# A change to a kernel

A Trainium2 kernel in Tile for eight cores. Each change is traced through the code before it is run; then its result is given, and at the end why.

## The inputs

From the reference program:

~~~python
kernel_name = 'mk_recurrent_d1_jaxref_r8_e7a584'
_drawn_inputs = setup_float32
def setup_float32(seed: int=0):
    np.random.seed(seed)
    _w = jnp.asarray
    def _L0_attn_setup():
        import jax, jax.numpy as jnp
        import numpy as np
        DIM = 512
        N_HEADS = 32
        HEAD_DIM = DIM // N_HEADS
        key = jax.random.key(0)
        k0, k1, k2, k3, k4 = jax.random.split(key, 5)
        B, T = (2, 256)
        x = jax.random.normal(k0, (B, T, DIM), dtype=jnp.float32)
        s = 1.0 / np.sqrt(DIM)
        wq = jax.random.normal(k1, (DIM, DIM), dtype=jnp.float32) * s
        wk = jax.random.normal(k2, (DIM, HEAD_DIM), dtype=jnp.float32) * s
        wv = jax.random.normal(k3, (DIM, HEAD_DIM), dtype=jnp.float32) * s
        wo = jax.random.normal(k4, (DIM, DIM), dtype=jnp.float32) * s
        return {'x': x, 'wq': wq, 'wk': wk, 'wv': wv, 'wo': wo}
    _L0_attn_in = _L0_attn_setup()
    def _L0_ffn_setup():
        import jax, jax.numpy as jnp
        import numpy as np
        THRESHOLD = 3.0
        def _ste_quant_rows(a):
            scale = jnp.max(jnp.abs(a), axis=-1, keepdims=True) / 127.0
            scale = jnp.maximum(scale, 1e-08)
            q = jnp.clip(jnp.round(a / scale), -127.0, 127.0) * scale
            return a + jax.lax.stop_gradient(q - a)
        def _linear8bit(x, W, b):
            col_max = jnp.max(jnp.abs(x), axis=tuple(range(x.ndim - 1)))
            outlier = col_max > THRESHOLD
            x_in = jnp.where(outlier, 0.0, x)
            x_out = jnp.where(outlier, x, 0.0)
            y = _ste_quant_rows(x_in) @ _ste_quant_rows(W).T
            y = y + x_out @ W.T + b
            return y
        key = jax.random.key(0)
        k1, k2, k3, k4, k5 = jax.random.split(key, 5)
        dim1, dim2 = (512, 2048)
        x = jax.random.normal(k1, (4, 256, dim1), dtype=jnp.float32)
        W1 = jax.random.normal(k2, (dim2, dim1), dtype=jnp.float32) * 0.02
        b1 = jax.random.normal(k3, (dim2,), dtype=jnp.float32) * 0.01
        W2 = jax.random.normal(k4, (dim1, dim2), dtype=jnp.float32) * 0.02
        b2 = jax.random.normal(k5, (dim1,), dtype=jnp.float32) * 0.01
        return {'x': x, 'W1': W1, 'b1': b1, 'W2': W2, 'b2': b2}
    _L0_ffn_in = _L0_ffn_setup()
    _d = {'L0_attn_x': _L0_attn_in['x'], 'L0_attn_wq': _L0_attn_in['wq'], 'L0_attn_wk': _L0_attn_in['wk'], 'L0_attn_wv': _L0_attn_in['wv'], 'L0_attn_wo': _L0_attn_in['wo'], 'L0_ffn_W1': _L0_ffn_in['W1'], 'L0_ffn_b1': _L0_ffn_in['b1'], 'L0_ffn_W2': _L0_ffn_in['W2'], 'L0_ffn_b2': _L0_ffn_in['b2']}
    _x0 = _d['L0_attn_x']
    _d['L0_attn_x'] = jax.random.normal(jax.random.fold_in(jax.random.key(0), 1), (4, 512, 512), dtype=_x0.dtype)
    del _x0
    return _d
def setup_float32(seed=0):
    import zlib
    import numpy as np
    out = dict(_drawn_inputs(seed))
    spreads = {}
    factors = {'L0_ffn_b1': 64.0, 'L0_ffn_b2': 62.185}
    for name, (base, spread) in spreads.items():
        noise = np.random.default_rng([zlib.crc32(name.encode()), seed]).standard_normal(out[name].shape)
        drawn = base * np.exp(spread * noise) if base else spread * noise
        out[name] = jnp.asarray(drawn.astype(out[name].dtype))
    for name, factor in factors.items():
        out[name] = (out[name] * factor).astype(out[name].dtype)
    return out
def setup_inputs():
    return {k: jnp.asarray(v).astype(jnp.bfloat16) for k, v in setup_float32(0).items()}
~~~

## The kernel

This version passes the check below.

~~~python
from concourse import mybir
import concourse.bass as bass
from concourse.libnrt import ArmIdentity
from concourse.replica_groups import get_cc_xor_peer_info
ACT = mybir.ActivationFunctionType
OP = mybir.AluOpType
AX = mybir.AxisListType
BF = mybir.dt.bfloat16
F32 = mybir.dt.float32
I16 = mybir.dt.int16
MAGIC = 12582912.0
G8 = [list(range(8))]
def input_shard_spec():
    return {
        "L0_attn_x": (("core_a", "core_b"), None, None),
        "L0_ffn_W1": (("core_a", "core_b", "hbm"), None),
        "L0_ffn_W2": (("core_a", "core_b", "hbm"), None),
    }
def arrivals(arm):
    return sum(get_cc_xor_peer_info(arm.logical + r, r, node_id_4=arm.node_id_4).peer_dma_mask.bit_count()
               for r in range(1, 8))
def kernel(tc, ins, outs):
    nc = tc.nc
    x_d = ins["L0_attn_x"][:, :, :]
    wq_d = ins["L0_attn_wq"][:, :]
    wk_d = ins["L0_attn_wk"][:, :]
    wv_d = ins["L0_attn_wv"][:, :]
    wo_d = ins["L0_attn_wo"][:, :]
    w1_d = ins["L0_ffn_W1"][:, :]
    b1_d = ins["L0_ffn_b1"]
    w2_d = ins["L0_ffn_W2"][:, :]
    b2_d = ins["L0_ffn_b2"]
    out_d = outs[0][:, :, :]
    pid = nc.partition_id()
    par = pid % 2
    E = mybir.EngineType
    with (
        tc.sbuf_pool(name="const", bufs=1) as cp,
        tc.sbuf_pool(name="work", bufs=1) as wp,
        tc.sbuf_pool(name="attn", bufs=2) as ap,
        tc.sbuf_pool(name="prob", bufs=8) as pp,
        tc.psum_pool(name="psS", bufs=2) as psS,
        tc.psum_pool(name="psO", bufs=1) as psO,
        tc.psum_pool(name="psM", bufs=2) as psM,
    ):
        xsrc = x_d.rearrange("o (h j s) c -> (o j) h s c", h=2, s=2)
        xt = wp.tile([128, 2, 2, 512], BF, name="xt")
        for h in range(2):
            nc.sync.dma_start(out=xt[:, h], in_=xsrc[:, h])
        w1 = wp.tile([128, 2, 512], BF, name="w1")
        nc.sync.dma_start(out=w1[:], in_=w1_d.rearrange("(t p) c -> p t c", p=128))
        wq = wp.tile([128, 4, 512], BF, name="wq")
        nc.sync.dma_start(out=wq[:], in_=wq_d.rearrange("(t p) d -> p t d", p=128))
        wkv = wp.tile([128, 4, 2, 16], BF, name="wkv")
        nc.sync.dma_start(out=wkv[:, :, 0], in_=wk_d.rearrange("(t p) d -> p t d", p=128))
        nc.sync.dma_start(out=wkv[:, :, 1], in_=wv_d.rearrange("(t p) d -> p t d", p=128))
        w2 = wp.tile([128, 1024], BF, name="w2")
        nc.sync.dma_start(out=w2[:], in_=w2_d.rearrange("o (h i) -> (o h) i", h=2))
        b1n = cp.tile([16, 128], BF, name="b1n")
        wo = wp.tile([128, 4, 512], BF, name="wo")
        b2bc = cp.tile([128, 512], BF, name="b2bc")
        cm1 = wp.tile([128, 4], F32, name="cm1")
        cm1a = wp.tile([128, 8, 4], F32, name="cm1a")
        cm2 = wp.tile([128, 16], F32, name="cm2")
        cm2a = wp.tile([128, 8, 16], F32, name="cm2a")
        w1s = [wp.tile([128, 4, 128], BF, name=f"w1s{i}") for i in range(2)]
        w1a = [wp.tile([128, 8, 4, 128], BF, name=f"w1a{i}") for i in range(2)]
        w2s = wp.tile([128, 64, 16], BF, name="w2s")
        w2a = wp.tile([128, 8, 64, 16], BF, name="w2a")
        oa = [wp.tile([128, 8, 512], BF, name=f"oa{i}") for i in range(2)]
        shared = [cm1a[:], cm2a[:], w1a[0][:], w1a[1][:], w2a[:], oa[0][:], oa[1][:]]
        with (
            tc.collective(replica_groups=G8, shared_outs=shared, sems=8) as cc,
            tc.manual_schedule(engines={E.PE, E.DVE, E.Activation, E.Pool}),
        ):
            def gather(i, dst, src, pat):
                inc = cc.remote_dma_broadcast_einops(dst, src, remote_sem=cc.sems[i], repeat=pat)
                cc.wait_inc(cc.sems[i], inc, acquire=[dst])
            eps = cp.tile([128, 1], F32, name="eps")
            nc.vector.memset(eps[:], 1e-5)
            one1 = cp.tile([1, 1], F32, name="one1")
            nc.vector.memset(one1[:], 1.0)
            mhalf = cp.tile([128, 2], F32, name="mhalf")
            nc.vector.memset(mhalf[:], -0.5)
            zz = cp.tile([128, 512], BF, name="zz")
            nc.gpsimd.memset(zz[:].bitcast(F32), 0.0)
            pwarm = psS.tile([128, 512], F32, name="pwarm", tag="s")
            def keep_warm(n):
                for _ in range(n):
                    nc.tensor.matmul(pwarm[:], lhsT=zz[:, 0:128], rhs=zz[:], start=True, stop=True)
            nc.sync.dma_start(out=b1n[:], in_=b1_d.rearrange("(i p) -> i p", p=128))
            nc.sync.dma_start(out=wo[:], in_=wo_d.rearrange("(t p) d -> p t d", p=128))
            nc.sync.dma_start(out=b2bc[:], in_=b2_d[None, :].to_broadcast([128, 512]))
            warm = cp.tile([128, 1], F32, name="warm")
            nc.scalar.activation(warm[:], eps[:], ACT.Sqrt)
            idf = cp.tile([128, 128], F32, name="idf")
            nc.gpsimd.memset(idf[:], 0.0)
            nc.gpsimd.affine_select(out=idf[:], in_=idf[:], compare_op=OP.not_equal, fill=1.0, base=0,
                                    pattern=[[-1, 128]], channel_multiplier=1)
            wkp = wp.tile([128, 4, 4, 32], BF, name="wkp")
            nc.vector.memset(wkp[:], 0.0)
            vz = wp.tile([128, 4, 48], BF, name="vz")
            nc.vector.memset(vz[:], 0.0)
            idb = cp.tile([128, 128], BF, name="idb")
            nidb = cp.tile([128, 128], BF, name="nidb")
            nc.vector.tensor_copy(idb[:], idf[:])
            nc.vector.tensor_scalar(out=nidb[:], in0=idf[:], scalar1=-1.0, scalar2=None, op0=OP.mult)
            mk2 = cp.tile([128, 2, 64], BF, name="mk2")
            nc.gpsimd.memset(mk2[:], 1.0)
            for par_v in range(2):
                nc.gpsimd.affine_select(out=mk2[0:64, par_v], in_=mk2[0:64, par_v], compare_op=OP.is_ge, fill=0.0,
                                        base=0, pattern=[[1, 64]], channel_multiplier=-1)
                nc.gpsimd.affine_select(out=mk2[64:128, par_v], in_=mk2[64:128, par_v], compare_op=OP.is_ge, fill=0.0,
                                        base=par_v - 1, pattern=[[1, 64]], channel_multiplier=-1)
            mk = cp.tile([128, 64], BF, name="mk")
            oz = cp.tile([128, 64], BF, name="oz")
            nc.gpsimd.memset(oz[:], 0.0)
            nc.gpsimd.memset(oz[:, 31:32], 1.0)
            oz0 = cp.tile([128, 32], BF, name="oz0")
            nc.gpsimd.memset(oz0[:], 1.0)
            nc.gpsimd.memset(oz0[:, 1:8], 0.0)
            wqp = wp.tile([128, 4, 8, 4, 32], BF, name="wqp")
            nc.gpsimd.memset(wqp[:].bitcast(F32), 0.0)
            sel = cp.tile([128, 4, 4, 2, 16], BF, name="sel")
            r16 = cp.tile([128, 1], F32, name="r16")
            nc.gpsimd.memset(r16[:], 0.0)
            for i in range(4):
                nc.gpsimd.affine_select(out=r16[:], in_=r16[:], compare_op=OP.not_equal, fill=1.0, base=-16 - 32 * i,
                                        pattern=[[0, 1]], channel_multiplier=1)
            xn = wp.tile([128, 2, 2, 512], BF, name="xn")
            xT = wp.tile([128, 4, 4, 2, 64], BF, name="xT")
            def own(ct):
                return xT[:, ct, :, 0, :]
            tps = {}
            def tokens(s, h):
                return xt[:, h, bass.ds(par if s == 0 else 1 - par, 1), :].rearrange("p s c -> p (s c)")
            def stats(s, h, mv):
                st = wp.tile([128, 6], F32, name=f"st{s}{h}")
                nc.vector.bn_stats(out=st[:], in_=tokens(s, h))
                nc.vector.bn_aggr(out=mv, in_=st[:])
            def transposes(s, h):
                tp = psM.tile([128, 4, 128], BF, name="tp", tag="m")
                tps[s, h] = tp
                for ct in range(4):
                    nc.tensor.transpose(tp[:, ct], xn[:, s, h, ct * 128:(ct + 1) * 128], idb[:])
            def untranspose(s, h):
                nc.scalar.copy(xT[:, :, 2 * h:2 * h + 2, s, :], tps[s, h][:].rearrange("p c (b j) -> p c b j", b=2))
            def row_scale(mx, n, tag):
                sc = wp.tile([n, mx.shape[1]], F32, name=f"sc{tag}")
                iv = wp.tile([n, mx.shape[1]], F32, name=f"iv{tag}")
                nc.vector.tensor_scalar(out=sc[:], in0=mx, scalar1=1.0 / 127.0, scalar2=1e-8, op0=OP.mult, op1=OP.max)
                nc.vector.reciprocal(iv[:], sc[:])
                return sc, iv
            def quant(eng, dst, src, sc, iv, tag, width):
                y = wp.tile([128, width], F32, name=f"y{tag}", tag=f"y{width}")
                eng.tensor_scalar(out=y[:], in0=src, scalar1=iv, scalar2=MAGIC, op0=OP.mult, op1=OP.add)
                eng.tensor_scalar(out=dst, in0=y[:], scalar1=-MAGIC, scalar2=sc, op0=OP.add, op1=OP.mult)
            w1T = wp.tile([128, 2, 4, 128], BF, name="w1T")
            mxw1 = [wp.tile([128, 1], F32, name=f"mxw1{t}") for t in range(2)]
            mv0 = [wp.tile([128, 2], F32, name=f"mv0{h}") for h in range(2)]
            rs0 = [wp.tile([128, 1], F32, name=f"rs0{h}") for h in range(2)]
            q1 = wp.tile([128, 2, 512], BF, name="q1")
            yw1 = wp.tile([128, 2, 512], F32, name="yw1", tag="y4")
            kT = wp.tile([128, 4, 128], BF, name="kT")
            qT = wp.tile([128, 8, 256], BF, name="qT")
            def w1_max(t):
                nc.vector.tensor_reduce(out=mxw1[t][:], in_=w1[:, t], op=OP.max, axis=AX.X, apply_absolute_value=True)
            def normalise(h):
                nc.vector.reciprocal(rs0[h][:], rs0[h][:])
                nc.vector.tensor_scalar(out=xn[:, 0, h], in0=tokens(0, h), scalar1=mv0[h][:, 0:1], scalar2=rs0[h][:],
                                        op0=OP.subtract, op1=OP.mult)
            def w1_transposes(t):
                tp = psO.tile([128, 4, 128], BF, name="tpw", tag="od"[t])
                for ct in range(4):
                    nc.tensor.transpose(tp[:, ct], w1[:, t, ct * 128:(ct + 1) * 128], idb[:])
                return tp
            def w1_delta(t):
                pd = [psO.tile([128, 2, 128], F32, name="pd", tag=tag) for tag in "od"]
                for ct in range(4):
                    c = slice(ct * 128, (ct + 1) * 128)
                    o = pd[ct // 2][:, ct % 2]
                    nc.tensor.matmul(o, lhsT=q1[:, t, c], rhs=idb[:], start=True, stop=False)
                    nc.tensor.matmul(o, lhsT=w1[:, t, c], rhs=nidb[:], start=False, stop=True)
                return pd
            def w1_mix(t, pd):
                dw = wp.tile([128, 2, 128], BF, name=f"dw{t}")
                for ct in range(2):
                    nc.scalar.mul(dw[:, ct], pd[1][:, ct], non1[:, 2 + ct:3 + ct])
                    nc.vector.scalar_tensor_tensor(out=w1s[t][:, ct], in0=pd[0][:, ct], scalar=non1[:, ct:ct + 1],
                                                   in1=w1T[:, t, ct], op0=OP.mult, op1=OP.add)
                return dw
            def round1(eng, dst, src, iv):
                eng.tensor_scalar(out=dst, in0=src, scalar1=iv, scalar2=MAGIC, op0=OP.mult, op1=OP.add)
            def round2(eng, dst, src, sc):
                eng.tensor_scalar(out=dst, in0=src, scalar1=-MAGIC, scalar2=sc, op0=OP.add, op1=OP.mult)
            def q_weights(ct, e):
                src = wq[:, ct].rearrange("p (n e d) -> p n e d", e=2, d=16)[:, :, e]
                (nc.scalar.copy if e else nc.gpsimd.tensor_copy)(
                    wqp[:, ct, 4 * e:4 * e + 4, :, 0:16].rearrange("p g i d -> p (g i) d"), src)
            pqs = {}
            def q_group(g2):
                if g2 == 0:
                    pqs[0] = pqs[1] = psS.tile([128, 2, 2, 256], F32, name="pq", tag="s")
                elif g2 > 1:
                    pqs[g2] = psM.tile([128, 2, 256], F32, name="pq", tag="m")
                for k in range(2):
                    for ct in range(4):
                        o = pqs[g2][:, k] if g2 > 1 else pqs[g2][:, k, g2]
                        nc.tensor.matmul(o, lhsT=wqp[:, ct, 4 * k + g2].rearrange("p i d -> p (i d)"),
                                         rhs=own(ct), start=ct == 0, stop=ct == 3)
            def q_copy(n):
                d = qT[:].rearrange("p (k g) t -> p k g t", k=2)
                nc.scalar.copy(d[:, :, n] if n > 1 else d[:, :, 0:2], pqs[n][:])
            keep_warm(6)
            for h in range(2):
                stats(0, h, mv0[h][:])
                nc.scalar.activation(rs0[h][:], mv0[h][:, 1:2], ACT.Sqrt, bias=eps[:])
            nc.scalar.activation(warm[:], eps[:], ACT.Exp)
            for h in range(2):
                normalise(h)
                transposes(0, h)
                keep_warm(2)
            tpw = [w1_transposes(0)]
            tpw.append(w1_transposes(1))
            cmh = wp.tile([128, 2, 4], F32, name="cmh")
            nc.vector.tensor_reduce(out=cmh[:, 0], in_=tps[0, 0][:], op=OP.max, axis=AX.X, apply_absolute_value=True)
            untranspose(0, 0)
            nc.vector.tensor_reduce(out=cmh[:, 1], in_=tps[0, 1][:], op=OP.max, axis=AX.X, apply_absolute_value=True)
            untranspose(0, 1)
            nc.vector.tensor_tensor(cm1[:], cmh[:, 0], cmh[:, 1], op=OP.max)
            for ct in range(4):
                q_weights(ct, 0)
            gather(0, cm1a[:], cm1[:], "R p f -> S p R f")
            w1_max(0)
            scw10, ivw10 = row_scale(mxw1[0][:], 128, "w10")
            mv1 = wp.tile([128, 2, 2], F32, name="mv1")
            rs1 = wp.tile([128, 2], F32, name="rs1")
            nm1 = wp.tile([128, 2], F32, name="nm1")
            for h in range(2):
                stats(1, h, mv1[:, h])
            nc.vector.tensor_scalar(out=rs1[:], in0=mv1[:, :, 1], scalar1=1e-5, scalar2=None, op0=OP.add)
            round1(nc.gpsimd, yw1[:, 0], w1[:, 0], ivw10[:])
            round2(nc.gpsimd, q1[:, 0], yw1[:, 0], scw10[:])
            nc.gpsimd.tensor_tensor(rs1[:], rs1[:], mhalf[:], op=OP.pow)
            nc.scalar.copy(w1T[:, 0], tpw[0][:])
            for ct in range(4):
                q_weights(ct, 1)
            b1T = wp.tile([128, 16], F32, name="b1T")
            pb1 = psS.tile([128, 16], BF, name="pb1", tag="s")
            nc.tensor.transpose(pb1[:], b1n[:], idb[0:16, 0:16])
            nc.scalar.copy(b1T[:], pb1[:])
            pqn = psS.tile([128, 2, 512], F32, name="pqn", tag="s")
            for t in range(2):
                for ct in range(4):
                    for b in range(2):
                        nc.tensor.matmul(pqn[64 * b:64 * b + 64, t], lhsT=own(ct)[:, 2 * t + b], rhs=wq[:, ct],
                                         start=ct == 0, stop=ct == 3, tile_position=(0, 64 * b))
            n2 = wp.tile([128, 2, 4], F32, name="n2")
            for t in range(2):
                qs = ap.tile([128, 512], F32, name="qs", tag="y")
                nc.scalar.activation(qs[:], pqn[:, t], ACT.Square, accum_out=n2[:, 0, t:t + 1])
            nc.scalar.copy(w1T[:, 1], tpw[1][:])
            q_group(0)
            pd1 = [w1_delta(0)]
            q_group(1)
            def masks(cma, n, tag):
                cg = wp.tile([128, n], F32, name=f"cg{tag}")
                non = wp.tile([128, n], F32, name=f"non{tag}")
                keep = wp.tile([128, n], I16, name=f"keep{tag}")
                nc.vector.tensor_reduce(out=cg[:], in_=cma[:].rearrange("p r f -> p f r"), op=OP.max, axis=AX.X)
                nc.vector.tensor_scalar(out=non[:], in0=cg[:], scalar1=3.0, scalar2=None, op0=OP.is_le)
                nc.vector.tensor_scalar(out=keep[:], in0=cg[:], scalar1=3.0, scalar2=32767.0, op0=OP.is_le, op1=OP.mult)
                return cg, non, keep
            def tokens_max(m, tag):
                tp = psM.tile([128, 2, 128], BF, name="tp", tag="m")
                mx = wp.tile([128, 2], F32, name=f"mx{tag}")
                for t in range(2):
                    nc.tensor.transpose(tp[:, t], m[:, t * 128:(t + 1) * 128], idb[:])
                return tp, mx
            _, non1, keep1 = masks(cm1a, 4, "1")
            nc.vector.scalar_tensor_tensor(out=nm1[:], in0=mv1[:, :, 0], scalar=-1.0, in1=rs1[:], op0=OP.mult, op1=OP.mult)
            nc.scalar.activation(xn[:, 1, 0], tokens(1, 0), ACT.Identity, scale=rs1[:, 0:1], bias=nm1[:, 0:1])
            nc.gpsimd.tensor_scalar(out=xn[:, 1, 1], in0=tokens(1, 1), scalar1=rs1[:, 1:2], scalar2=nm1[:, 1:2],
                                    op0=OP.mult, op1=OP.add)
            for ct in range(4):
                nc.gpsimd.tensor_copy(wkp[:, ct, :, 0:16], wkv[:, ct, 0].unsqueeze(1).to_broadcast([128, 4, 16]))
            transposes(1, 0)
            untranspose(1, 0)
            transposes(1, 1)
            untranspose(1, 1)
            m1 = wp.tile([128, 4, 256], BF, name="m1")
            for ct in range(4):
                nc.vector.tensor_scalar(out=m1[:, ct].rearrange("p (a b) -> p a b", a=4).bitcast(I16),
                                        in0=own(ct).bitcast(I16), scalar1=keep1[:, ct:ct + 1],
                                        scalar2=None, op0=OP.bitwise_and)
            for k in (2, 1):
                nc.vector.tensor_tensor(m1[:, 0:k], m1[:, 0:k], m1[:, k:2 * k], op=OP.max)
            tpx, mxx = tokens_max(m1[:, 0], "x")
            dw = w1_mix(0, pd1[0])
            nc.vector.tensor_reduce(out=mxx[:], in_=tpx[:], op=OP.max, axis=AX.X)
            sc1, iv1 = row_scale(mxx[:], 128, "x")
            nc.vector.tensor_tensor(w1s[0][:, 2:4], dw[:], w1T[:, 0, 2:4], op=OP.add)
            gather(1, w1a[0][:], w1s[0][:], "R p a b -> S p R a b")
            qx = wp.tile([128, 2, 512], BF, name="qx")
            yx = [wp.tile([128, 512], F32, name=f"yx{h}") for h in range(2)]
            xq = wp.tile([128, 4, 256], BF, name="xq")
            for h in range(2):
                round1(nc.vector, yx[h][:], xn[:, 0, h], iv1[:, h:h + 1])
            for h in range(2):
                round2(nc.vector, qx[:, h], yx[h][:], sc1[:, h:h + 1])
            pk = psM.tile([128, 512], F32, name="pk", tag="m")
            for ct in range(4):
                nc.tensor.matmul(pk[:], lhsT=wkp[:, ct].rearrange("p i d -> p (i d)"),
                                 rhs=xT[:, ct].rearrange("p b s j -> p (b s j)"), start=ct == 0, stop=ct == 3)
            nc.scalar.activation(kT[:].rearrange("p b k -> p (b k)"), pk[:], ACT.Identity, bias=r16[:])
            pv = psM.tile([128, 4, 2, 16], F32, name="pv", tag="m")
            for kb in range(4):
                for ct in range(4):
                    nc.tensor.matmul(pv[:, kb].rearrange("p a d -> p (a d)"), lhsT=xT[:, ct, kb].rearrange("p s j -> p (s j)"),
                                     rhs=wkv[:, ct].rearrange("p a d -> p (a d)"), start=ct == 0, stop=ct == 3)
            nc.scalar.copy(vz[:, :, 16:32], pv[:, :, 1])
            ks = wp.tile([128, 4, 16], F32, name="ks")
            nc.scalar.activation(ks[:], pv[:, :, 0], ACT.Square)
            q_copy(0)
            nc.vector.tensor_copy(n2[:, 0, 2:4], n2[:, 0, 0:2])
            nc.vector.tensor_reduce(out=n2[:, 1], in_=ks[:], op=OP.add, axis=AX.X)
            nm = wp.tile([128, 2], F32, name="nm")
            nc.vector.tensor_reduce(out=nm[:], in_=n2[:], op=OP.max, axis=AX.X)
            w1_max(1)
            scw11, ivw11 = row_scale(mxw1[1][:], 128, "w11")
            round1(nc.gpsimd, yw1[:, 1], w1[:, 1], ivw11[:])
            round2(nc.gpsimd, q1[:, 1], yw1[:, 1], scw11[:])
            pdx = [psM.tile([128, 2, 256], F32, name="pdx0", tag="m"), psO.tile([128, 2, 256], F32, name="pdx1", tag="o")]
            for h in range(2):
                for ct in range(4):
                    c = slice(ct * 128, (ct + 1) * 128)
                    o = pdx[ct // 2][:, ct % 2, h * 128:(h + 1) * 128]
                    nc.tensor.matmul(o, lhsT=qx[:, h, c], rhs=idb[:], start=True, stop=False)
                    nc.tensor.matmul(o, lhsT=xn[:, 0, h, c], rhs=nidb[:], start=False, stop=True)
            q_group(2)
            pn = psO.tile([1, 2, 128], F32, name="pn", tag="d")
            for k in range(2):
                nc.tensor.transpose(pn[:, k], nm[:, k:k + 1], idf[:])
            q_group(3)
            dx = wp.tile([128, 2, 256], BF, name="dx")
            for ct in range(2):
                nc.scalar.mul(dx[:, ct], pdx[1][:, ct], non1[:, 2 + ct:3 + ct])
                nc.vector.scalar_tensor_tensor(out=xq[:, ct].rearrange("p (a b) -> p a b", a=4),
                                               in0=pdx[0][:, ct].rearrange("p (a b) -> p a b", a=4),
                                               scalar=non1[:, ct:ct + 1], in1=own(ct), op0=OP.mult, op1=OP.add)
            nc.vector.tensor_tensor(xq[:, 2:4].rearrange("p c (a b) -> p c a b", a=4),
                                    dx[:].rearrange("p c (a b) -> p c a b", a=4), xT[:, 2:4, :, 0, :], op=OP.add)
            big = wp.tile([1, 2], F32, name="big")
            nc.vector.tensor_reduce(out=big[:], in_=pn[:], op=OP.max, axis=AX.X)
            nc.vector.tensor_tensor(big[:, 0:1], big[:, 0:1], big[:, 1:2], op=OP.mult)
            safe = wp.tile([1, 1], mybir.dt.int32, name="safe")
            nc.vector.tensor_scalar(out=safe[:], in0=big[:, 0:1], scalar1=16.0 * 60.0 ** 2, scalar2=None, op0=OP.is_le)
            q_copy(2)
            q_copy(3)
            pd1.append(w1_delta(1))
            dw = w1_mix(1, pd1[1])
            nc.vector.tensor_tensor(w1s[1][:, 2:4], dw[:], w1T[:, 1, 2:4], op=OP.add)
            nc.vector.tensor_copy(mk[:], mk2[:, bass.ds(par, 1), :].rearrange("p s q -> p (s q)"))
            def shift():
                am = wp.tile([128, 2, 4, 2, 64], F32, name="am", tag="m2")
                am1 = wp.tile([128, 2, 2, 4, 64], BF, name="am1", tag="y4")
                nc.gpsimd.memset(am[:], 0.0)
                nc.gpsimd.memset(am1[:], 0.0)
                for t in range(2):
                    nc.gpsimd.affine_select(out=am[:, t, :, 0], in_=am[:, t, :, 0], compare_op=OP.is_ge, fill=-1e38,
                                            base=128 * t, pattern=[[-64, 4], [-1, 64]], channel_multiplier=1)
                    for v in range(2):
                        nc.gpsimd.affine_select(out=am1[:, v, t], in_=am1[:, v, t], compare_op=OP.is_ge, fill=-1e38,
                                                base=128 * t + v - 1, pattern=[[-64, 4], [-1, 64]], channel_multiplier=1)
                    nc.vector.tensor_copy(am[:, t, :, 1], am1[:, bass.ds(par, 1), t].rearrange("p v b j -> p (v b) j"))
                sh = wp.tile([128, 2, 4, 32], BF, name="sh")
                nc.vector.memset(sh[:], 0.0)
                mr = wp.tile([128, 2, 4], F32, name="mr")
                for g in range(8):
                    for t in range(2):
                        for i in range(4):
                            r0 = 32 * i
                            sr = psS.tile([128, 512], F32, name="sr", tag="s")
                            nc.tensor.matmul(sr[:], lhsT=qT[r0:r0 + 17, g, 128 * t:128 * t + 128],
                                             rhs=kT[r0:r0 + 17].rearrange("p b k -> p (b k)"),
                                             start=True, stop=True, tile_position=(r0, 0))
                            sm = ap.tile([128, 512], F32, name="sm", tag="y")
                            nc.vector.tensor_tensor(sm[:], sr[:], am[:, t].rearrange("p b s j -> p (b s j)"), op=OP.add)
                            nc.vector.tensor_reduce(out=mr[:, t, i:i + 1], in_=sm[:], op=OP.max, axis=AX.X)
                    nc.vector.tensor_scalar(out=sh[:, :, :, 16], in0=mr[:], scalar1=-1.0, scalar2=None, op0=OP.mult)
                    st_ = psS.tile([128, 2, 128], BF, name="st_", tag="s")
                    for t in range(2):
                        nc.tensor.transpose(st_[:, t], sh[:, t].rearrange("p i d -> p (i d)"), idb[:])
                    nc.vector.tensor_tensor(qT[:, g], qT[:, g], st_[:].rearrange("p t q -> p (t q)"), op=OP.add)
            hT = wp.tile([128, 16, 256], BF, name="hT")
            phs = {}
            def ffn1(t, rp):
                ffn1_mm(t, rp)
                ffn1_out(t, rp)
            def ffn1_mm(t, rp):
                pool, tag = {2: (psO, "o"), 3: (psO, "d")}.get(t * 4 + rp, (psM, "m"))
                ph = phs[t, rp] = pool.tile([128, 2, 256], F32, name="ph", tag=tag)
                for k in range(2):
                    for ct in range(4):
                        nc.tensor.matmul(ph[:, k], lhsT=w1a[t][:, rp * 2 + k, ct], rhs=xq[:, ct], start=ct == 0, stop=ct == 3)
            def ffn1_out(t, rp):
                ph = phs[t, rp]
                i0 = rp * 4 + t
                for k in range(2):
                    i = i0 + 2 * k
                    if rp % 2:
                        nc.vector.tensor_scalar(out=hT[:, i], in0=ph[:, k], scalar1=b1T[:, i:i + 1], scalar2=None, op0=OP.add)
                    else:
                        nc.scalar.activation(hT[:, i], ph[:, k], ACT.Identity, bias=b1T[:, i:i + 1])
                nc.vector.tensor_reduce(out=cm2[:, i0:i0 + 3:2], in_=hT[:, i0:i0 + 3:2], op=OP.max, axis=AX.X,
                                        apply_absolute_value=True)
            nc.gpsimd.memset(sel[:], 0.0)
            for G in range(4):
                nc.gpsimd.affine_select(out=sel[:, G], in_=sel[:, G], compare_op=OP.not_equal, fill=1.0, base=-G,
                                        pattern=[[-32, 4], [-4, 2], [0, 16]], channel_multiplier=1)
            aT = wp.tile([128, 4, 256], BF, name="aT")
            first = ((0, 64), (0, 0, 0, 64))
            start = ((0, 128), (0, 128, 256, 384))
            nums, dens, probs = {}, {}, {}
            def score(half, G, e, u, kT, qT):
                es = (0, 1) if half == 0 else (e,)
                w = 192 if half == 0 else 448
                s_ = psS.tile([128, 2, 512], F32, name="s", tag="s")
                p = probs[half, G, e, u] = pp.tile([128, 2, len(es), w], BF, name="p", tag=f"p{half}")
                for n, e_ in enumerate(es):
                    for kb in range(len(first[half])):
                        f, c = first[half][kb], n * w + start[half][kb]
                        for v in range(2):
                            r0 = 32 * (2 * u + v)
                            nc.tensor.matmul(s_[:, v, c:c + 128 - f], lhsT=kT[r0:r0 + 17, kb],
                                             rhs=qT[r0:r0 + 17, e_ * 4 + G, 128 * half + f:128 * half + 128],
                                             start=True, stop=True, tile_position=(r0, 0))
                nc.scalar.activation(p[:].rearrange("p v e n -> p v (e n)"), s_[:, :, 0:len(es) * w], ACT.Exp, scale=0.25)
                eng = nc.vector if half == 0 and u else nc.gpsimd
                if half == 0:
                    d = p[:].rearrange("p v e (x q) -> p (v e) x q", q=64)[:, :, 0:3:2, :]
                    m = mk[:].unsqueeze(1).unsqueeze(1).to_broadcast([128, 4, 2, 64])
                else:
                    d = p[:, :, 0].rearrange("p v (x q) -> p v x q", q=64)[:, :, 4:7:2, :]
                    m = mk[:].unsqueeze(1).unsqueeze(1).to_broadcast([128, 2, 2, 64])
                eng.tensor_tensor(d, d, m, op=OP.mult)
            def values(half, G, es):
                if G == 0 and 0 in es:
                    nums[half] = psO.tile([128, 4, 128], F32, name="num", tag="o")
                    dens[half] = psO.tile([128, 128], F32, name="den", tag="d")
                num, den, nkb = nums[half], dens[half], len(first[half])
                for nd in range(2):
                    for e in es:
                        g = e * 4 + G
                        for kb in range(nkb):
                            f, c = first[half][kb], start[half][kb]
                            for i in range(4):
                                u, v = divmod(i, 2)
                                if half == 0:
                                    rhs = probs[0, G, 0, u][:, v, e, c:c + 128 - f]
                                else:
                                    rhs = probs[1, G, e, u][:, v, 0, c:c + 128 - f]
                                beg, end = G == 0 and e == 0 and kb == 0, G == 3 and e == 1 and kb == nkb - 1
                                if nd == 0:
                                    o, lhs = num[32 * i:32 * i + 32, G, f:128], vz[:, kb, 16 - 16 * e:48 - 16 * e]
                                else:
                                    o, lhs = den[32 * i:32 * i + 32, f:128], oz[:, 31 - g:63 - g] if g else oz0[:]
                                nc.tensor.matmul(o, lhsT=lhs, rhs=rhs, start=beg, stop=end, skip_group_check=True,
                                                 tile_position=(0, 32 * i))
            hd = {}
            def heads_copy(half):
                rd = ap.tile([128, 128], BF, name="rd", tag="rd")
                ns = ap.tile([128, 4, 128], F32, name="ns", tag="ns")
                nc.scalar.copy(ns[:], nums[half][:])
                ds = ap.tile([128, 128], F32, name="ds", tag="ds")
                nc.scalar.copy(ds[:], dens[half][:])
                hd[half] = ns, rd, ds
            def heads_recip(half):
                ns, rd, ds = hd[half]
                with nc.allow_low_precision("softmax weights are bf16"):
                    nc.vector.reciprocal(rd[:], ds[:])
            def heads(half):
                ns, rd, ds = hd[half]
                pb = psO.tile([128, 4, 128], F32, name="pb", tag="o")
                for G in range(4):
                    nc.tensor.matmul(pb[:, G], lhsT=sel[:, G].rearrange("p i e d -> p (i e d)"), rhs=rd[:],
                                     start=True, stop=True)
                nc.vector.tensor_tensor(aT[:, :, 128 * half:128 * half + 128], ns[:], pb[:], op=OP.mult)
            def sc0(G):
                for u in range(2):
                    score(0, G, 0, u, kT, qT)
            def sc1(G, e):
                for u in range(2):
                    score(1, G, e, u, kT, qT)
            def val(half, G):
                values(half, G, (0, 1))
            mxw2 = wp.tile([128, 1], F32, name="mxw2")
            q2 = wp.tile([128, 1024], BF, name="q2")
            w2T = wp.tile([128, 64, 16], BF, name="w2T")
            q2T = wp.tile([128, 64, 16], BF, name="q2T")
            mrow = wp.tile([1, 64], F32, name="mrow")
            mrow2 = wp.tile([1, 64, 2], F32, name="mrow2")
            w2x = {}
            def w2_max():
                nc.vector.tensor_reduce(out=mxw2[:], in_=w2[:], op=OP.max, axis=AX.X, apply_absolute_value=True)
            def w2_row():
                w2x["p"] = psO.tile([128, 2, 256], F32, name="prc", tag="d")
                pr = w2x["p"][0:1, 0, 0:128]
                nc.tensor.transpose(pr, mxw2[:], idf[:])
                nc.vector.tensor_reduce(out=mrow[:], in_=pr.rearrange("p (o h) -> p o h", h=2), op=OP.max, axis=AX.X)
                nc.vector.tensor_copy(mrow2[:], mrow[:].unsqueeze(2).to_broadcast([1, 64, 2]))
            def w2_quant():
                pc = w2x["p"][:, 1, 0:1]
                nc.tensor.matmul(pc, lhsT=mrow2[:].rearrange("p o h -> p (o h)"), rhs=one1[:], start=True, stop=True)
                sc, iv = row_scale(pc, 128, "w2")
                yw2 = wp.tile([128, 1024], F32, name="yw2", tag="y4")
                round1(nc.gpsimd, yw2[:], w2[:], iv[:])
                round2(nc.gpsimd, q2[:], yw2[:], sc[:])
            def w2_transposes(src, dst, f):
                tp = psS.tile([128, 8, 128], BF, name="tp", tag="s")
                for i in range(8):
                    nc.tensor.transpose(tp[:, i], src[:, i * 128:(i + 1) * 128], idb[:])
                nc.scalar.mul(dst[:].rearrange("p o (h i) -> p h i o", h=2), tp[:].rearrange("p i (o h) -> p h i o", h=2), f)
            w2_max()
            ffn1_mm(0, 0)
            safe_v = nc.values_load(safe[0:1, 0:1], engines=(E.PE, E.DVE, E.Pool), min_val=0, max_val=1)
            ffn1_out(0, 0)
            ffn1_mm(0, 1)
            with tc.If(safe_v == 0):
                shift()
            gather(2, w1a[1][:], w1s[1][:], "R p a b -> S p R a b")
            w2_row()
            ffn1_out(0, 1)
            sc0(0)
            ffn1_mm(0, 2)
            w2_quant()
            ffn1_out(0, 2)
            ffn1(0, 3)
            sc0(1)
            ffn1(1, 0)
            ffn1_mm(1, 1)
            sc0(2)
            ffn1_out(1, 1)
            w2_transposes(q2, q2T, 1.0)
            ffn1_mm(1, 2)
            sc0(3)
            ffn1_out(1, 2)
            ffn1(1, 3)
            gather(3, cm2a[:], cm2[:], "R p f -> S p R f")
            w2_transposes(w2, w2T, 2.0 ** -24)
            val(0, 0)
            val(0, 1)
            sc1(0, 0)
            val(0, 2)
            val(0, 3)
            heads_copy(0)
            heads_recip(0)
            sc1(0, 1)
            cg2, non2, keep2 = masks(cm2a, 16, "2")
            non2b = wp.tile([128, 16], BF, name="non2b")
            nc.vector.tensor_copy(non2b[:], non2[:])
            nc.vector.tensor_tensor(w2s[:], q2T[:], non2b[:].unsqueeze(1).to_broadcast([128, 64, 16]), op=OP.mult)
            nc.vector.tensor_tensor(w2s[:], w2s[:], w2T[:], op=OP.add)
            gather(4, w2a[:], w2s[:], "R p a b -> S p R a b")
            up2 = wp.tile([128, 16], F32, name="up2")
            nc.vector.tensor_scalar(out=up2[:], in0=non2[:], scalar1=1.0 - 2.0 ** 24, scalar2=2.0 ** 24, op0=OP.mult, op1=OP.add)
            hS = wp.tile([128, 16, 256], BF, name="hS")
            m2 = wp.tile([128, 16, 256], BF, name="m2", tag="m2")
            def h_masked(i):
                if i % 2:
                    nc.scalar.mul(hS[:, i], hT[:, i], up2[:, i:i + 1])
                else:
                    nc.gpsimd.tensor_scalar(out=hS[:, i], in0=hT[:, i], scalar1=up2[:, i:i + 1], scalar2=0.0,
                                            op0=OP.mult, op1=OP.add)
                nc.vector.tensor_scalar(out=m2[:, i].bitcast(I16), in0=hT[:, i].bitcast(I16), scalar1=keep2[:, i:i + 1],
                                        scalar2=None, op0=OP.bitwise_and)
            heads(0)
            for i in range(6):
                h_masked(i)
            sc1(1, 0)
            for i in range(6, 12):
                h_masked(i)
            sc1(1, 1)
            for i in range(12, 16):
                h_masked(i)
            val(1, 0)
            for k in (8, 4, 2, 1):
                nc.vector.tensor_tensor(m2[:, 0:k], m2[:, 0:k], m2[:, k:2 * k], op=OP.max)
            tph, mxh = tokens_max(m2[:, 0], "h")
            nc.vector.tensor_reduce(out=mxh[:], in_=tph[:], op=OP.max, axis=AX.X)
            sc2, iv2 = row_scale(mxh[:], 128, "h")
            bc = psM.tile([128, 256], F32, name="bc", tag="m")
            for t in range(2):
                nc.tensor.matmul(bc[:, t * 128:(t + 1) * 128], lhsT=iv2[:, t:t + 1].to_broadcast([128, 128]),
                                 rhs=idf[:], start=True, stop=True)
            hq = wp.tile([128, 2, 16, 128], BF, name="hq", tag="m2")
            py = []
            zh = {}
            def h_scale(n):
                t, i = zs[n]
                zh[n] = ap.tile([128, 4, 128], F32, name="zh", tag=f"zh{n % 2}")
                c = slice(t * 128, (t + 1) * 128)
                nc.vector.tensor_tensor(zh[n][:], hS[:, i:i + 4, c], bc[:, c].unsqueeze(1).to_broadcast([128, 4, 128]), op=OP.mult)
            def h_round(n):
                t, i = zs[n]
                y, o = zh[n][:].rearrange("p i j -> p (i j)"), hq[:, t, i:i + 4].rearrange("p i j -> p (i j)")
                if n in (1, 3, 5):
                    nc.gpsimd.tensor_scalar(out=y, in0=y, scalar1=1.0, scalar2=MAGIC, op0=OP.mult, op1=OP.add)
                    nc.gpsimd.tensor_scalar(out=o, in0=y, scalar1=-MAGIC, scalar2=1.0, op0=OP.add, op1=OP.mult)
                else:
                    nc.vector.tensor_scalar(out=o, in0=y, scalar1=MAGIC, scalar2=MAGIC, op0=OP.add, op1=OP.subtract)
            def ffn2(t, i, c=slice(0, 512)):
                for k in range(i, i + 4):
                    nc.tensor.matmul(py[t][:, c], lhsT=hq[:, t, k], rhs=w2a[:, c.start // 64:c.stop // 64, :, k],
                                     start=k == 0, stop=k == 15)
            zs = [(t, i) for t in range(2) for i in range(0, 16, 4)]
            od = out_d.rearrange("b (h j s) c -> j h b s c", h=2, s=2)
            rank = nc.sync.partition_id()
            us = {}
            pws = {}
            def gate(t, c):
                w = c.stop - c.start
                y = ap.tile([128, w], F32, name="y", tag="y")
                th = ap.tile([128, w], F32, name="th", tag="th")
                u = us[t, c.start] = ap.tile([128, w], BF, name="u", tag="u")
                nc.vector.scalar_tensor_tensor(out=y[:], in0=py[t][:, c], scalar=sc2[:, t:t + 1], in1=b2bc[:, c], op0=OP.mult, op1=OP.add)
                nc.scalar.activation(th[:], y[:], ACT.Tanh, scale=0.5)
                nc.vector.scalar_tensor_tensor(out=u[:], in0=th[:], scalar=1.0, in1=y[:], op0=OP.add, op1=OP.mult)
            def project(t):
                pws[t] = psS.tile([128, 512], F32, name="pw", tag="s")
                for G in range(4):
                    nc.tensor.matmul(pws[t][:], lhsT=aT[:, G, t * 128:(t + 1) * 128], rhs=wo[:, G], start=G == 0, stop=G == 3)
            def output(t, c, sem):
                u = us[t, c.start]
                nc.vector.scalar_tensor_tensor(out=u[:], in0=pws[t][:, c], scalar=0.5, in1=u[:], op0=OP.mult, op1=OP.mult)
                nc.vector.tensor_tensor(oa[t][:, 0, c], u[:], xt[:, t, bass.ds(par, 1), c].rearrange("p s c -> p (s c)"), op=OP.add)
                for arm in tc.SwitchCoreId([E.Pool], n=128):
                    r = arm.logical % 8
                    if r:
                        to = get_cc_xor_peer_info(arm.logical, r, node_id_4=arm.node_id_4)
                        cc.remote_dma(oa[t][:, r, c], oa[t][:, 0, c], remote_sem=cc.sems[sem], pid=to.peer_pid,
                                      routing_id=to.peer_routing_id, dma_engine_mask=to.peer_dma_mask)
                    else:
                        cc.wait_inc(cc.sems[sem], arrivals(arm), acquire=[oa[t][:, :, c]])
                with tc.If(rank == 0):
                    if c == full:
                        nc.sync.dma_start(out=od[:, t].rearrange("j b s c -> j b (s c)"),
                                          in_=oa[t][:].rearrange("j (b s) c -> j b (s c)", s=2))
                    else:
                        for p in range(2):
                            nc.sync.dma_start(out=od[:, t, :, p, c], in_=oa[t][:, p::2, c])
            def stay_warm(n):
                for _ in range(n):
                    nc.tensor.matmul(py[-1][:], lhsT=zz[:, 0:128], rhs=zz[:], start=True, stop=True)
            def z(n):
                if n < 7:
                    h_scale(n + 1)
                h_round(n)
            full, left, right = slice(0, 512), slice(0, 256), slice(256, 512)
            def out_bank(t):
                py.append(psM.tile([128, 512], F32, name=f"py{t}", tag="m"))
            h_scale(0)
            sc1(2, 0)
            out_bank(0)
            stay_warm(4)
            z(0)
            z(1)
            ffn2(*zs[0])
            sc1(2, 1)
            z(2)
            ffn2(*zs[1])
            val(1, 1)
            z(3)
            ffn2(*zs[2])
            z(4)
            sc1(3, 0)
            ffn2(*zs[3])
            out_bank(1)
            z(5)
            gate(0, full)
            sc1(3, 1)
            ffn2(*zs[4], left)
            val(1, 2)
            z(6)
            ffn2(*zs[5], left)
            project(0)
            z(7)
            ffn2(*zs[6], left)
            output(0, full, 5)
            val(1, 3)
            heads_copy(1)
            heads_recip(1)
            ffn2(*zs[7], left)
            heads(1)
            gate(1, left)
            project(1)
            for n in range(4, 8):
                ffn2(*zs[n], right)
            output(1, left, 6)
            gate(1, right)
            output(1, right, 7)
~~~

## The check

Each version is built for the chip and then run in the instruction-level simulator with its race detector on. The run must end, and the outputs must be finite and agree with the reference within bounds. A version can fail by a data race, a semaphore race, a deadlock, NaN or inf, wrong values, a read of memory that it has not written, or a refusal by the build. The simulator fills memory that was never written with NaN and refuses most reads of bytes that still belong to an earlier tile. Tile gives a tile its slot at its first write; tiles of one tag take their slots in the order in which the code first writes them, while other ready work may be reordered; a deadlock over slots is found when the kernel is built.

## Change 1, to the kernel above

~~~diff
--- before.py
+++ after.py
@@ -38,7 +38,7 @@
         tc.sbuf_pool(name="const", bufs=1) as cp,
         tc.sbuf_pool(name="work", bufs=1) as wp,
         tc.sbuf_pool(name="attn", bufs=2) as ap,
-        tc.sbuf_pool(name="prob", bufs=8) as pp,
+        tc.sbuf_pool(name="prob", bufs=14) as pp,
         tc.psum_pool(name="psS", bufs=2) as psS,
         tc.psum_pool(name="psO", bufs=1) as psO,
         tc.psum_pool(name="psM", bufs=2) as psM,
@@ -408,7 +408,7 @@
                 i0 = rp * 4 + t
                 for k in range(2):
                     i = i0 + 2 * k
-                    if rp % 2:
+                    if rp % 2 and (t, rp) != (1, 1):
                         nc.vector.tensor_scalar(out=hT[:, i], in0=ph[:, k], scalar1=b1T[:, i:i + 1], scalar2=None, op0=OP.add)
                     else:
                         nc.scalar.activation(hT[:, i], ph[:, k], ACT.Identity, bias=b1T[:, i:i + 1])
@@ -426,7 +426,7 @@
                 es = (0, 1) if half == 0 else (e,)
                 w = 192 if half == 0 else 448
                 s_ = psS.tile([128, 2, 512], F32, name="s", tag="s")
-                p = probs[half, G, e, u] = pp.tile([128, 2, len(es), w], BF, name="p", tag=f"p{half}")
+                p = probs[half, G, e, u] = pp.tile([128, 2, len(es), w], BF, name="p", tag="p")
                 for n, e_ in enumerate(es):
                     for kb in range(len(first[half])):
                         f, c = first[half][kb], n * w + start[half][kb]
@@ -521,7 +521,6 @@
                 for i in range(8):
                     nc.tensor.transpose(tp[:, i], src[:, i * 128:(i + 1) * 128], idb[:])
                 nc.scalar.mul(dst[:].rearrange("p o (h i) -> p h i o", h=2), tp[:].rearrange("p i (o h) -> p h i o", h=2), f)
-            w2_max()
             ffn1_mm(0, 0)
             safe_v = nc.values_load(safe[0:1, 0:1], engines=(E.PE, E.DVE, E.Pool), min_val=0, max_val=1)
             ffn1_out(0, 0)
@@ -529,29 +528,27 @@
             with tc.If(safe_v == 0):
                 shift()
             gather(2, w1a[1][:], w1s[1][:], "R p a b -> S p R a b")
-            w2_row()
             ffn1_out(0, 1)
             sc0(0)
-            ffn1_mm(0, 2)
-            w2_quant()
-            ffn1_out(0, 2)
+            ffn1(0, 2)
+            w2_max()
             ffn1(0, 3)
             sc0(1)
             ffn1(1, 0)
-            ffn1_mm(1, 1)
+            w2_row()
+            ffn1(1, 1)
+            w2_quant()
             sc0(2)
-            ffn1_out(1, 1)
-            w2_transposes(q2, q2T, 1.0)
-            ffn1_mm(1, 2)
-            sc0(3)
-            ffn1_out(1, 2)
+            ffn1(1, 2)
             ffn1(1, 3)
             gather(3, cm2a[:], cm2[:], "R p f -> S p R f")
-            w2_transposes(w2, w2T, 2.0 ** -24)
+            sc0(3)
+            w2_transposes(q2, q2T, 1.0)
             val(0, 0)
             val(0, 1)
+            w2_transposes(w2, w2T, 2.0 ** -24)
+            val(0, 2)
             sc1(0, 0)
-            val(0, 2)
             val(0, 3)
             heads_copy(0)
             heads_recip(0)
@@ -567,14 +564,13 @@
             hS = wp.tile([128, 16, 256], BF, name="hS")
             m2 = wp.tile([128, 16, 256], BF, name="m2", tag="m2")
             def h_masked(i):
-                if i % 2:
+                if i % 4 == 1:
                     nc.scalar.mul(hS[:, i], hT[:, i], up2[:, i:i + 1])
                 else:
                     nc.gpsimd.tensor_scalar(out=hS[:, i], in0=hT[:, i], scalar1=up2[:, i:i + 1], scalar2=0.0,
                                             op0=OP.mult, op1=OP.add)
                 nc.vector.tensor_scalar(out=m2[:, i].bitcast(I16), in0=hT[:, i].bitcast(I16), scalar1=keep2[:, i:i + 1],
                                         scalar2=None, op0=OP.bitwise_and)
-            heads(0)
             for i in range(6):
                 h_masked(i)
             sc1(1, 0)
@@ -583,7 +579,12 @@
             sc1(1, 1)
             for i in range(12, 16):
                 h_masked(i)
+            heads(0)
             val(1, 0)
+            sc1(2, 0)
+            jw = psM.tile([128, 512], F32, name="jw", tag="m")
+            for _ in range(4):
+                nc.tensor.matmul(jw[:], lhsT=zz[:, 0:128], rhs=zz[:], start=True, stop=True)
             for k in (8, 4, 2, 1):
                 nc.vector.tensor_tensor(m2[:, 0:k], m2[:, 0:k], m2[:, k:2 * k], op=OP.max)
             tph, mxh = tokens_max(m2[:, 0], "h")
@@ -604,11 +605,7 @@
             def h_round(n):
                 t, i = zs[n]
                 y, o = zh[n][:].rearrange("p i j -> p (i j)"), hq[:, t, i:i + 4].rearrange("p i j -> p (i j)")
-                if n in (1, 3, 5):
-                    nc.gpsimd.tensor_scalar(out=y, in0=y, scalar1=1.0, scalar2=MAGIC, op0=OP.mult, op1=OP.add)
-                    nc.gpsimd.tensor_scalar(out=o, in0=y, scalar1=-MAGIC, scalar2=1.0, op0=OP.add, op1=OP.mult)
-                else:
-                    nc.vector.tensor_scalar(out=o, in0=y, scalar1=MAGIC, scalar2=MAGIC, op0=OP.add, op1=OP.subtract)
+                nc.vector.tensor_scalar(out=o, in0=y, scalar1=MAGIC, scalar2=MAGIC, op0=OP.add, op1=OP.subtract)
             def ffn2(t, i, c=slice(0, 512)):
                 for k in range(i, i + 4):
                     nc.tensor.matmul(py[t][:, c], lhsT=hq[:, t, k], rhs=w2a[:, c.start // 64:c.stop // 64, :, k],
@@ -660,42 +657,43 @@
             def out_bank(t):
                 py.append(psM.tile([128, 512], F32, name=f"py{t}", tag="m"))
             h_scale(0)
-            sc1(2, 0)
+            sc1(2, 1)
             out_bank(0)
             stay_warm(4)
             z(0)
+            ffn2(*zs[0])
             z(1)
-            ffn2(*zs[0])
-            sc1(2, 1)
+            sc1(3, 0)
+            ffn2(*zs[1])
             z(2)
-            ffn2(*zs[1])
+            ffn2(*zs[2])
+            z(3)
+            sc1(3, 1)
+            ffn2(*zs[3])
+            z(4)
+            gate(0, full)
             val(1, 1)
-            z(3)
-            ffn2(*zs[2])
-            z(4)
-            sc1(3, 0)
-            ffn2(*zs[3])
             out_bank(1)
+            ffn2(*zs[4], left)
             z(5)
-            gate(0, full)
-            sc1(3, 1)
-            ffn2(*zs[4], left)
+            project(0)
+            ffn2(*zs[5], left)
+            z(6)
             val(1, 2)
-            z(6)
-            ffn2(*zs[5], left)
-            project(0)
+            ffn2(*zs[6], left)
             z(7)
-            ffn2(*zs[6], left)
             output(0, full, 5)
             val(1, 3)
             heads_copy(1)
             heads_recip(1)
             ffn2(*zs[7], left)
+            gate(1, left)
             heads(1)
-            gate(1, left)
+            ffn2(*zs[4], right)
+            ffn2(*zs[5], right)
             project(1)
-            for n in range(4, 8):
-                ffn2(*zs[n], right)
+            ffn2(*zs[6], right)
+            ffn2(*zs[7], right)
             output(1, left, 6)
             gate(1, right)
             output(1, right, 7)
~~~

### Trace

1. The hunks in order.
- `prob` pool: `bufs` 8 to 14. In `score` the tags `p0` and `p1` become one tag, `p`.
- `ffn1_out`: the `(1, 1)` tile moves from VectorE to ScalarE.
- `w2_max`, `w2_row`, `w2_quant`, both `w2_transposes`, `sc0(2)`, `sc0(3)`, `sc1(0, 0)` and `val(0, 2)` are reordered. This touches PSUM tags `s`, `o`, `d` and `m`.
- `h_masked`: i = 3, 7, 11, 15 move from ScalarE to GpSimd.
- `heads(0)` moves after the last `h_masked`, and `sc1(2, 0)` moves ahead of the max chain. A new PSUM tile `jw` (tag `m`) gets four matmuls.
- `h_round`: n = 1, 3, 5 move to VectorE.
- Tail: `sc1`, `ffn2`, `gate`, `val`, `project` and `heads(1)` are reordered. `gather` indices and semaphores 5, 6, 7 keep their order.

2. Space for `p`. A half-0 tile is 2·2·192·2 = 1536 B and a half-1 tile is 2·448·2 = 1792 B. Before: 8·1536 + 8·1792 = 26624 B. After: 14·1792 = 25088 B, so the pool shrinks.

3. Does the 14-slot ring ever need a slot that only later PE work frees? There are 24 tiles. Numbers 0-7 are `sc0(0..3)`, 8-9 `sc1(0,0)`, 10-11 `sc1(0,1)`, 12-13 `sc1(1,0)`, 14-15 `sc1(1,1)`, 16-17 `sc1(2,0)`, 18-19 `sc1(2,1)`, 20-21 `sc1(3,0)`, 22-23 `sc1(3,1)`. Tile 14 is the first that needs a release. By then `val(0,0)` to `val(0,3)` all stand earlier in the code, so eight slots are freed by earlier PE work. At `sc1(3,1)` the sixteen half-1 tiles are wanted. `val(1, 0)`, which reads both e for G = 0, already stands before `sc1(2, 0)`, so at most 12 are live. The fit holds although `val(1, 1)` now comes after `sc1(3, 1)`.

4. Mixed shapes in one slot: could stale bytes be read? The Exp writes the whole of `p`. Half 0 covers 2·192 = 384 columns of `s_`, made of 128 + 64 per e. Half 1 covers 128·3 + 64 = 448. All are written by the score matmuls first.

5. Tags `o` and `d`, one bank each. `ffn1(0, 2)` takes `o` and `ffn1(0, 3)` takes `d`. `w2_row`'s `prc` formerly took `d` before `ffn1(0, 3)`; now it takes it after, waiting on that tile's VectorE bias adds, which stand earlier on VectorE. `w2_quant` reads `pc` before `val(0, 0)` opens `den` in `d`. Writer of `mxw2` before its transpose: `w2_max()` follows `ffn1(0, 2)`, and `w2_row()` follows `ffn1(1, 0)`. The order is sound.

6. `q2` before `w2_transposes(q2, ...)`: `w2_quant` puts both roundings on GpSimd before `sc0(2)`'s masks, and the transposes come after `sc0(3)`. `yw2` in tag `y4` still follows `yw1` and `am1`. `q2T` and `w2T` are both written by ScalarE before the two `w2s` operations.

7. Can the new position of `sc0(3)` after `gather(3, ...)` close a cycle on GpSimd? The gather needs `cm2` from `ffn1_out(1, 3)`, rp = 3, on VectorE. VectorE's earlier work includes the u = 1 masks of `sc0(0..2)`, fed by earlier Exps, and `w2_quant`'s `row_scale`. None needs GpSimd work placed after the gather. All eight cores send before they wait. No cycle appears.

8. `heads(0)`: `pb` takes `o` after `nc.scalar.copy(ns[:], nums[half][:])`, and `val(1, 0)` opens `num` in `o` only after `pb` is read into `aT`. `den` in `d` follows the `ds` copy. `project(0)`, the first reader of `aT`, is far later.

9. Tag `m`, two slots. First-write order now: `ph(1,2)`, `ph(1,3)`, `jw`, `tph`, `bc`, `py0`, `py1`. `jw` is [128, 512] F32, one 2 KiB bank; its operands `zz` are set at the start. Its slot is free after its fourth matmul, since nothing reads it. `tph` waits on `ph(1,3)`'s bias adds; `bc` takes a slot after `jw`; `py0` takes one after `tensor_reduce` has read `tph`.

10. `py1` is the tight one. `bc` is read by `h_scale(7)`, called in `z(6)`, after the first `ffn2(*zs[4], left)`. VectorE reads `py0` in `gate(0, full)` before that, so `py1` gets `py0`'s slot. `gate(0, full)` reads `py0`, and it now stands right after `z(4)`, before `out_bank(1)` and `ffn2(*zs[4], left)`. Its inputs `ffn2(*zs[0])` to `ffn2(*zs[3])` are all issued before it. `stay_warm(4)` touches `py[-1]`, which is `py0` then, and k = 0 restarts with `start=True`. Closed by the placement of `gate(0, full)`.

11. Does each `ffn2` follow its `z`? The sequence is z0 f0, z1 f1, z2 f2, z3 f3, z4, f4, z5 f5, z6 f6, z7, f7: each chunk of `hq` is rounded first. `hq` reuses `m2`'s slot after `tokens_max` has transposed `m2[:, 0]`, before `h_scale(0)`.

12. Operands on new engines. `h_round` reads `y` (SBUF F32) and adds then subtracts MAGIC; the Trainium skill gives VectorE fp32 internal compute, so the rounding is the same as for n = 0. GpSimd `h_masked` reads `hT` and `up2`, both SBUF. ScalarE reading `ph` from PSUM with bias `b1T` is the form used for even rp.

13. Tag `s`: `project(0)` holds `pws[0]` until `output(0, full, 5)`, with no other `s` tile first written in between. Every `sc1` is earlier.

14. `py1` halves: `ffn2(*zs[4], right)` starts a group in the bank that `gate(1, left)` reads. On the skill's PSUM page `start` clears bits, not data, so finished left sums stay. The same-bank read and write need an order, which Tile makes because both are in one tile. VectorE runs `gate(1, left)` before `heads(1)`'s multiply; that multiply waits on PE's `pb` matmuls, which stand before the right-half `ffn2`. No loop forms.

15. Weighing: no fault found. The riskiest new access is the first write of `py1` while `bc` is still live; it is closed by `gate(0, full)` standing before `ffn2(*zs[4], left)`. Next is the shared `p` ring, closed by `val(1, 0)` before `sc1(2, 0)`. The forecast is that the version passes.

Verdict before the run: it passes the check (chance of passing: 88 in 100).

### Result

The version passed the check.

## Why change 1 passed

A near version deadlocked:

~~~text
concourse.bass_interp.DeadlockException: Deadlock detected!
Tile p_1612 (needed by I-1621, InstActivation from kernel.py::438) is waiting for a slot of tag 'p1' of pool 'prob' (bufs=8); all of that tag's slots are held by p_1383, p_1395, p_1419, p_1431, p_1523, p_1535, p_1573, p_1585.
Tile s_1649 (needed by I-1651, InstMatmult from kernel.py::435) is waiting for a slot of tag 's' (without tag= or offset=, a tile's tag is its name) of pool 'psS' (bufs=2); all of that tag's slots are held by s_1611, s_1623.
If the tiles on a line above must be live at the same time, raise bufs= for their tag or give some of them another tag.
[cut]
~~~

From that version to this one:

~~~diff
--- before.py
+++ after.py
@@ -39,5 +39,5 @@
         tc.sbuf_pool(name="work", bufs=1) as wp,
         tc.sbuf_pool(name="attn", bufs=2) as ap,
-        tc.sbuf_pool(name="prob", bufs=8) as pp,
+        tc.sbuf_pool(name="prob", bufs=14) as pp,
         tc.psum_pool(name="psS", bufs=2) as psS,
         tc.psum_pool(name="psO", bufs=1) as psO,
@@ -427,5 +427,5 @@
                 w = 192 if half == 0 else 448
                 s_ = psS.tile([128, 2, 512], F32, name="s", tag="s")
-                p = probs[half, G, e, u] = pp.tile([128, 2, len(es), w], BF, name="p", tag=f"p{half}")
+                p = probs[half, G, e, u] = pp.tile([128, 2, len(es), w], BF, name="p", tag="p")
                 for n, e_ in enumerate(es):
                     for kb in range(len(first[half])):
~~~

The place most likely to break is the change in tail order. `val(1, 1)`, the reader that frees the G = 1 probability tiles, used to stand before `sc1(3, 0)`. It now stands after `sc1(3, 1)`.

With G = 0 freed by `val(1, 0)`, `sc1(1, ·)` and `sc1(2, ·)` leave 8 half-1 tiles live, and `sc1(3, ·)` wants 4 more: 12. The lines that hold this are `bufs=14` and the common `tag="p"`. All eight half-0 tiles are read by `val(0, ·)` earlier, so their slots serve half 1.

The near version kept 8 slots for `p1`. The holders come in pairs 12 ids apart, one pair for each `sc1` call, and only the gap from p_1431 to p_1523 has room for the 64 matmuls of `val(1, 0)`. So p_1612 is the first tile of `sc1(3, 0)`, and the eight holders are those of `sc1(1, ·)` and `sc1(2, ·)`. Its Exp, I-1621, has no slot, so s_1611 and s_1623 are not freed. The first score matmul of `sc1(3, 1)`, I-1651, then waits for a slot for s_1649. `val(1, 1)` follows that matmul on PE, one of the engines named in `tc.manual_schedule`, and does not run ahead of it, so the circle closes.

The rule is from the code and the message: a tile needs a free slot of its tag at its first write, and where `tc.manual_schedule` names PE, readers that stand on PE behind a matmul stalled by that wait cannot free it. Here the write that lacks the slot is on ScalarE, and the stall reaches PE through tag `s`.

On a chip. No chip run of this version is shown, and a pass in the simulator leaves that open.

The trace in hindsight. Step 3 decided it: with 14 slots, "at most 12 are live", although `val(1, 1)` follows `sc1(3, 1)`. Recounted, that is 4 tiles each for G = 1, 2 and 3.

Step 15 gives only half of the reason where it says the ring is "closed by `val(1, 0)` before `sc1(2, 0)`". The near version has that order too and deadlocked with 8 `p1` slots; the order brings the live tiles down to 12, and 14 shared slots hold them. Step 15 also put `py1` ahead of this ring, while the only deadlock shown lies in the ring. It is wrong to call that access new: before the change, too, `gate(0, full)` stood before `ffn2(*zs[4], left)` while `bc` was live.

Step 11 places the reuse of `m2`'s slot too early. `hq` gets the slot at its first write, in `h_round(0)`, which follows `h_scale(0)`; the reuse is still sound, since `m2` has been read by then.

The pass settles the slot doubts of steps 5, 9, 10 and 13 for the build, and the doubt of step 7 about a cycle for the build and the simulator.

To carry over. When the reader of a pool's tiles is moved, on an in-order engine, behind the work that feeds later producers, count the live tiles of that tag at the last producer before the reader, and compare the count with `bufs` for that tag.
